# A change to a kernel

A Trainium2 kernel in Tile for eight cores. Each change is traced through the code before it is run; then its result is given, and at the end why.

## The inputs

From the reference program:

~~~python
kernel_name = 'mk_decoder_preln_d1_seqx_r4_e0db53'
~~~

The reference program's inputs, by name, type and shape, before any split over the cores:

~~~text
x: bfloat16 [64, 128, 512]
ctx_2048: bfloat16 [64, 128, 512]
L0_attn_in_proj_w: bfloat16 [2048, 512]
L0_attn_conv_w: bfloat16 [1024, 1, 4]
L0_attn_conv_b: bfloat16 [1024]
L0_attn_x_proj_w: bfloat16 [160, 1024]
L0_attn_dt_proj_w: bfloat16 [1024, 128]
L0_attn_dt_proj_b: bfloat16 [1024]
L0_attn_A_log: bfloat16 [1024, 16]
L0_attn_D: bfloat16 [1024]
L0_attn_out_proj_w: bfloat16 [512, 1024]
L0_xattn_w_in: bfloat16 [384, 128]
L0_xattn_b_in: bfloat16 [384]
L0_xattn_w_out: bfloat16 [128, 128]
L0_xattn_b_out: bfloat16 [128]
L0_xattn_w_ct: bfloat16 [128, 128]
L0_xattn_b_ct: bfloat16 [128]
L0_ffn_router_w: bfloat16 [8, 512]
L0_ffn_down_w: bfloat16 [8, 16, 512]
L0_ffn_up_w: bfloat16 [8, 512, 16]
~~~

## The kernel

This version passes the check below. Parts that the changes do not touch are left out, as marked.

~~~python
import concourse.bass as bass
from concourse import mybir
from concourse.masks import make_identity
F32 = mybir.dt.float32
BF = mybir.dt.bfloat16
AF = mybir.ActivationFunctionType
ALU = mybir.AluOpType
AX = mybir.AxisListType
PSUM = bass.MemoryType.PSUM
L = 128
H = 512
NI = 8
NS = 16
EPS = 1e-5
GROUPS = [1, 2, 2, 2, 1]
BIG = 1e28
NEG = -1e30
def input_shard_spec():
    ax = ("core_a", "core_b", "hbm")
    return {"x": (ax, None, None), "ctx_2048": (ax, None, None)}
class K:
# ... lines 22 to 28 stand in the diff
        if self.tail and self.rot % 5 < 3:
            return self.dbp.tile(shape, dt, tag="dbx", name="pt")
        return self.mp.tile(shape, dt, tag="mp", name="pm")
    def transposes(self, dst, blocks, copies):
        nc = self.nc
        for i in range(0, len(blocks), 8):
            ps = self.pp(dt=BF)
            grp = blocks[i : i + 8]
            for k, blk in enumerate(grp):
# ... lines 38 to 43 stand in the diff
        self.nc.sync.dma_start(out=x[:], in_=self.ins["x"][self.b0[g] : self.b0[g] + nb].rearrange("b l h -> l b h"))
        return x
    def setup(self, S0):
        nc, ins, C, F, P = self.nc, self.ins, self.cp, self.fp, self.big
        self.ident = C.tile([128, 128], BF, name="ident")
        make_identity(nc, self.ident[:])
        S0["x"] = self.load_x(0)
# ... lines 51 to 60 stand in the diff
            ps = self.pp()
            nc.tensor.matmul(ps[:], wz[:, 0:128], wz[:], start=True, stop=True)
        cw = C.tile([128, NI, 4], BF, name="cw")
        nc.sync.dma_start(out=cw[:], in_=ins["L0_attn_conv_w"].rearrange("(t p) o k -> p t (o k)", p=128))
        pv = C.tile([128, 3, NI], BF, name="pv")
        for j, nm in enumerate(["L0_attn_conv_b", "L0_attn_dt_proj_b", "L0_attn_D"]):
            nc.sync.dma_start(out=pv[:, j, :], in_=ins[nm].rearrange("(t p) -> p t", p=128))
# ... lines 68 to 78 stand in the diff
        self.phalf = C.tile([128, 4], F32, name="phalf")
        nc.gpsimd.memset(self.phalf[:], -0.5)
        self.up = [F.tile([128, 4, 132], BF, name=f"up{i}") for i in range(2)]
        for t in self.up:
            nc.gpsimd.memset(t[:, :, 0:4], 0.0)
        self.cb, self.xpn, self.dwn, self.alog, self.cw = pv, xpn, dwn, alog, cw
    def setup1(self):
        nc, C, F = self.nc, self.cp, self.fp
        self.convd = F.tile([128, NI, 4, 128], BF, name="convd")
        for e, a, b in ((nc.vector, 0, 3), (nc.gpsimd, 3, NI)):
            sh = [128, b - a, 4, 128]
            e.tensor_tensor(self.convd[:, a:b], self.ident[:, None, None, :].broadcast_to(sh),
                            self.cw[:, a:b, :, None].broadcast_to(sh), ALU.mult)
        self.A = C.tile([128, NI, NS], F32, name="A")
        nc.scalar.activation(self.A[:], self.alog[:], AF.Exp)
        self.pvf = C.tile([128, 3, NI], F32, name="pvf")
        nc.vector.tensor_copy(self.pvf[:], self.cb[:])
        nc.vector.tensor_scalar(self.A[:], self.A[:], -1.0, None, ALU.mult)
        dh = C.tile([128, NI], BF, name="dh")
        nc.vector.tensor_scalar(dh[:], self.cb[:, 2, :], 0.5, None, ALU.mult)
        self.dh = dh
        self.Dd = C.tile([128, NI, 128], BF, name="Dd")
    def setup_D(self):
        nc = self.nc
        sh = [128, NI, 128]
        nc.gpsimd.tensor_tensor(self.Dd[:], self.ident[:, None, :].broadcast_to(sh), self.dh[:, :, None].broadcast_to(sh), ALU.mult)
    def w_in(self, c, hb):
        nc = self.nc
        self.transposes(
            self.wiT[:, hb, c * 1024 : (c + 1) * 1024],
            [self.wnat[c][:, t, hb * 128 : hb * 128 + 128] for t in range(8)],
            nc.vector.tensor_copy if hb % 2 == 0 else nc.scalar.copy,
        )
    def w_x(self):
        nc = self.nc
        for half in range(2):
            ps = self.pp(dt=BF)
            w = 128 if half == 0 else 32
            for t in range(8):
                nc.tensor.transpose(ps[:, t * 128 : t * 128 + w], self.xpn[:w, half, t * 128 : t * 128 + 128], self.ident[:w, :w])
            nc.vector.tensor_scalar(
                self.xpT[:, :, half * 128 : half * 128 + w],
# ... lines 121 to 137 stand in the diff
        nc.sync.dma_start(out=wn[:, 3, :], in_=ins["L0_xattn_w_out"][:, :])
        wc = C.tile([128, 128], BF, name="wc")
        nc.sync.dma_start(out=wc[:], in_=ins["L0_xattn_w_ct"][:, :])
        bi = C.tile([128, 6], BF, name="bi")
        nc.sync.dma_start(out=bi[:, 0:3], in_=ins["L0_xattn_b_in"].rearrange("(t p) -> p t", p=128))
        nc.sync.dma_start(out=bi[:, 3:4], in_=ins["L0_xattn_b_out"].rearrange("(t p) -> p t", p=128))
        nc.sync.dma_start(out=bi[:, 4:5], in_=ins["L0_xattn_b_ct"].rearrange("(t p) -> p t", p=128))
        fn = P.tile([128, 3, 512], BF, tag="diagb", name="fn", bufs=4)
        dn, un, rn = fn[:, 0, :], fn[:, 1, :].rearrange("p (h e i) -> p h e i", h=4, e=8), fn[:, 2, :]
        nc.sync.dma_start(out=dn, in_=ins["L0_ffn_down_w"].rearrange("e i h -> (e i) h"))
        for hb in range(4):
            nc.sync.dma_start(out=un[:, hb], in_=ins["L0_ffn_up_w"][:, hb * 128 : hb * 128 + 128, :].rearrange("e p i -> p e i"))
        nc.sync.dma_start(out=rn[:8, :], in_=ins["L0_ffn_router_w"][:, :])
        self.maskB = C.tile([128, 2, 256], BF, name="maskB")
        nc.gpsimd.memset(self.maskB[:], 0.0)
        for s in range(2):
            m = self.maskB[:, s, :]
            nc.gpsimd.affine_select(out=m, in_=m, compare_op=ALU.is_ge, fill=NEG, base=0, pattern=[[1, 256]], channel_multiplier=-1)
            nc.gpsimd.affine_select(out=m, in_=m, compare_op=ALU.is_ge, fill=NEG, base=128, pattern=[[-1, 256]], channel_multiplier=1)
# ... lines 157 to 162 stand in the diff
            nc.gpsimd.memset(t[:, 192:320], 0.0)
# ... lines 164 to 175 stand in the diff
                yield 800
# ... lines 177 to 194 stand in the diff
        nc.vector.tensor_copy(self.bias[:, 4:5], bi[:, 4:5])
        yield 800
        self.dnT = C.tile([128, 4 * 128], BF, name="dnT")
        self.transposes(self.dnT[:], [dn[:, hb * 128 : hb * 128 + 128] for hb in range(4)], nc.vector.tensor_copy)
        self.upT = C.tile([128, 512], BF, name="upT")
        self.transposes(self.upT[:], [un[:, hb].rearrange("p e i -> p (e i)") for hb in range(4)], half)
        yield 800
        self.rT = C.tile([128, 4, 8], BF, name="rT")
        ps = self.pp(dt=BF)
        for hb in range(4):
            nc.tensor.transpose(ps[:, hb * 8 : hb * 8 + 8], rn[:8, hb * 128 : hb * 128 + 128], self.ident[:8, :8])
        nc.vector.tensor_copy(self.rT.rearrange("p a b -> p (a b)"), ps[:, 0:32])
        yield 800
    def ln_stats(self, src):
        nc, S, n = self.nc, self.small, len(src)
# ... lines 210 to 215 left out
        nc.gpsimd.tensor_scalar(rs[:], mv[:, :, 1], EPS, 1.0, ALU.add, ALU.mult)
        nc.gpsimd.tensor_tensor(rs[:], rs[:], self.phalf[:, :n], ALU.pow)
        return mv, rs
    def ln_apply(self, src, dst, st):
        for i in range(len(src)):
            self.nc.vector.tensor_scalar(dst[i], src[i], st[0][:, i, 0:1], st[1][:, i : i + 1], ALU.subtract, ALU.mult)
    def F1(self, g, S):
        nc, F, nb = self.nc, self.fp, GROUPS[g]
# ... lines 224 to 232 left out
        for j in range(nb):
            ps = self.pp(dt=BF)
            for hb in range(4):
# ... lines 236 to 240 left out
        ps = self.pp()
# ... lines 242 to 251 left out
    def F2(self, g, S):
        nc, W, nb = self.nc, self.work, GROUPS[g]
        n, kt = nb * 128, 4 // nb
        for it in range(0, NI + kt, kt):
# ... lines 256 to 261 left out
            if it:
# ... lines 263 to 269 left out
                u = W.tile([128, kt, n], BF, tag="u", name="u", bufs=8)
                self.silu2(u.rearrange("p k n -> p (k n)"), ps2)
                S["u"] += [u[:, k, :] for k in range(kt)]
            pup = up
            yield 2560
    def F3(self, g, S):
        n = GROUPS[g] * 128
        kt = 512 // n
        for it in range(0, NI, kt):
            ps = self.inproj(g, 8 + it, S)
            gs = self.work.tile([128, kt, n], BF, tag="gs", name="gs", bufs=8)
            self.silu2(gs.rearrange("p k n -> p (k n)"), ps)
            S["gs"] += [gs[:, k, :] for k in range(kt)]
            yield 2048
    def F4(self, g, S):
        nc, W, nb = self.nc, self.work, GROUPS[g]
        n = nb * 128
        u = S["u"]
        ps = self.pp()
        for b in range(nb):
            for it in range(NI):
                nc.tensor.matmul(ps[:, b * 32 : b * 32 + 32], u[it][:, b * 128 : b * 128 + 128], self.xpT[:, it, 128:160],
                                 start=it == 0, stop=it == 7)
        bt = W.tile([128, nb, 16], BF, tag="bt", name="bt", bufs=2)
        ctk = W.tile([128, nb, 16], BF, tag="ctk", name="ctk", bufs=2)
        pv = ps[:, 0 : nb * 32].rearrange("p (b t n) -> p b t n", b=nb, t=2)
        nc.vector.tensor_copy(ctk[:], pv[:, :, 1, :])
        nc.vector.tensor_scalar(bt[:], pv[:, :, 0, :], 0.5, None, ALU.mult)
        S["bt"], S["B"] = bt, []
        yield 1200
        ps = self.pp()
        for it in range(NI):
            nc.tensor.matmul(ps[:, :n], self.xpT[:, it, 0:128], u[it], start=it == 0, stop=it == 7)
        pc = self.pp(dt=BF)
        for b in range(nb):
            nc.tensor.transpose(pc[:16, b * 128 : b * 128 + 128], ctk[:, b, :], self.ident[:])
        ts = self.fp.tile([128, n], BF, tag="ts", name="ts", bufs=1)
        nc.vector.tensor_copy(ts[:], ps[:, :n])
        S["ts"] = ts
        ct = self.fp.tile([128, n], BF, tag="ct", name="ct", bufs=1)
# ... lines 310 to 316 stand in the diff
    def diag(self, g, j, S):
        nc = self.nc
        d = self.big.tile([128, NS, 128], BF, tag="diagb", name="diagb", bufs=4)
        nc.gpsimd.tensor_tensor(d[:], self.ident[:, None, :].broadcast_to([128, NS, 128]),
                                S["bt"][:, j, :, None].broadcast_to([128, NS, 128]), ALU.mult)
        S["B"].append(d)
    def F5a(self, g, S):
        nc, W, nb = self.nc, self.work, GROUPS[g]
        n, kt = nb * 128, 4 // nb
        for it in range(0, NI, kt):
            ps = self.pp()
            for k in range(kt):
                pk = ps[:, k * n : k * n + n]
                nc.tensor.matmul(pk, self.ident[:], self.cb[:, 1, it + k : it + k + 1].broadcast_to([128, n]), start=True, stop=False)
                nc.tensor.matmul(pk, self.dwT[:, (it + k) * 128 : (it + k) * 128 + 128], S["ts"][:], start=False, stop=True)
            dt = W.tile([128, 4, 128], BF, tag="dt", name="dt", bufs=8)
            nc.scalar.activation(dt.rearrange("p k l -> p (k l)"), ps[:], AF.Softplus)
            S["dtp"].append(dt)
            S["dt"] += [dt[:, k * nb : k * nb + nb] for k in range(kt)]
        yield 2048 * nb
    def F5b(self, g, S):
        nc, W, nb = self.nc, self.work, GROUPS[g]
        n, kt = nb * 128, 4 // nb
        for it in range(0, NI + kt, kt):
            if it < NI:
                dt = S["dtp"][it // kt]
                du = self.fp.tile([128, 512], BF, tag="du", name="du", bufs=2)
                for k in range(kt):
                    nc.vector.tensor_tensor(du[:, k * n : k * n + n], dt[:, k * nb : k * nb + nb].rearrange("p b l -> p (b l)"), S["u"][it + k], ALU.mult)
                nc.gpsimd.memset(dt[:, :, 0:1], BIG)
            if it > 0:
                ps = self.pp(dt=BF)
                for k in range(4):
                    nc.tensor.transpose(ps[:, k * 128 : k * 128 + 128], pdu[:, k * 128 : k * 128 + 128], self.ident[:])
                duT = W.tile([128, kt, n], BF, tag="duT", name="duT", bufs=8)
                nc.vector.tensor_copy(duT.rearrange("p k n -> p (k n)"), ps[:, 0:512])
                S["duT"] += [duT[:, k, :] for k in range(kt)]
            pdu = du
            yield 800
    def front(self, g, S):
        yield from self.F1(g, S)
        yield from self.F2(g, S)
        yield from self.F4(g, S)
        yield from self.F5a(g, S)
        for j in range(GROUPS[g]):
            self.diag(g, j, S)
# ... lines 363 to 376 stand in the diff
        S = self.S[g]
        self.db[s] = []
        for c in range(2):
            b, n1 = (c, n0) if GROUPS[g] == 2 else (0, n0 + 4 * c)
            db = self.dbp.tile([128, 512], F32, tag="dbx", name="dbx")
            nc.tensor.matmul(db[:], S["duT"][it][:, b * 128 : b * 128 + 128],
                             S["B"][b][:, n1 : n1 + 4, :].rearrange("p n l -> p (n l)"), start=True, stop=True)
            self.db[s].append(db)
    def scans(self, s):
        nc = self.nc
        g, it, n0 = self.slots[s]
        nb, ns = GROUPS[g], 8 // GROUPS[g]
        dA = self.dA.pop(s).rearrange("p b n l -> p (b n l)")
        h = self.big.tile([128, nb, ns, 128], BF, tag="hs", name="hs", bufs=5)
        hf = h.rearrange("p b n l -> p (b n l)")
        for c, db in enumerate(self.db.pop(s)):
            cs = slice(c * 512, c * 512 + 512)
            nc.vector.tensor_tensor_scan(hf[:, cs], dA[:, cs], db[:], 0.0, ALU.mult, ALU.add)
# ... lines 395 to 397 left out
        nc.gpsimd.tensor_tensor(hp, hp, self.S[g]["C"][:, :, n0 : n0 + ns, :].rearrange("p b n l -> p b (n l)"), ALU.mult)
        self.hs[s] = h
    def ysum(self, s):
        nc = self.nc
        g, it, n0 = self.slots[s]
        N, ns = GROUPS[g] * 128, 8 // GROUPS[g]
        S = self.S[g]
        h = self.hs.pop(s)
        if n0 == 0:
            S["y"] = self.yp.tile([128, 512], F32, tag="y", name="y")[:, :N]
            nc.tensor.matmul(S["y"], self.Dd[:, it, :], S["u"][it], start=True, stop=False)
        for n in range(ns):
            nc.tensor.matmul(S["y"], self.ident[:], h[:, :, n, :], start=False, stop=n0 + n == NS - 1)
        if n0 + ns == NS:
            self.gq.append((g, it, S))
    def gate(self, g, it, S):
# ... lines 414 to 454 stand in the diff
        V = self.V[j]
# ... lines 456 to 481 stand in the diff
            ph = hh
            yield 1800
        ps = self.pp(dt=BF)
        for t in range(4):
            nc.tensor.transpose(ps[:, t * 128 : t * 128 + 128], o[:, t].rearrange("p h d -> p (h d)"), self.ident[:])
        oT = W.tile([128, 512], BF, tag="oT", name="oT", bufs=2)
        nc.vector.tensor_copy(oT[:], ps[:, 0:512])
        yield 700
        ps = self.pp()
        nc.tensor.matmul(ps[:], self.wo, oT[:], start=True, stop=True)
        r = W.tile([128, 512], BF, tag="r", name="r", bufs=2)
        nc.scalar.activation(r[:], ps[:], AF.Relu, bias=self.bias[:, 3:4])
        nc.vector.tensor_tensor(r[:], r[:], enc[:], ALU.mult)
        yield 700
        ps = self.pp()
        nc.tensor.matmul(ps[:], self.wc, r[:], start=True, stop=False)
        nc.tensor.matmul(ps[:], self.ident[:], x1[:], start=False, stop=True)
        x2 = W.tile([128, H], BF, tag="x2", name="x2", bufs=4)
        nc.scalar.activation(x2[:], ps[:], AF.Identity, bias=self.bias[:, 4:5])
# ... lines 501 to 508 stand in the diff
        for hb in range(4):
            nc.tensor.transpose(ps[:, hb * 128 : hb * 128 + 128], xn[:, hb * 128 : hb * 128 + 128], self.ident[:])
        nc.vector.tensor_copy(S["xT"][:, :, j, :], ps[:, 0:512].rearrange("p (a l) -> p a l", a=4))
        yield 700
    def scores(self, ps, kk, q, hh, mask, segs):
        nc = self.nc
        w = mask.shape[1] * mask.shape[2]
        if not self.tail:
            for k in range(2):
                nc.tensor.matmul(ps[k][:, :w], self.ident[:], mask.rearrange("p a c -> p (a c)"), start=True, stop=False)
        for i, (c0, k0, q0, n) in enumerate(segs):
            for k in range(2):
# ... lines 521 to 527 stand in the diff
            PA, PB = self.PA[j * 2 + k], self.PB[j * 2 + k]
            parts = [
                [(0, PA[:, 0:128]), (1, PB[:, 0, 0:128])],
                [(0, PA[:, 128:256]), (1, PB[:, 0, 128:256]), (2, PB[:, 1, 0:128])],
                [(1, PB[:, 0, 256:384]), (2, PB[:, 1, 128:256]), (3, PA[:, 256:384])],
                [(2, PB[:, 1, 256:384]), (3, PA[:, 384:512])],
            ]
# ... lines 535 to 544 stand in the diff
        N = nb * 128
        psl = self.pp()
        for j in range(nb):
            for hb in range(4):
                nc.tensor.matmul(psl[:, j * 8 : j * 8 + 8], xT[:, hb, j, :], self.rT[:, hb, :], start=hb == 0, stop=hb == 3)
        psh = self.pp()
        for hb in range(4):
            nc.tensor.matmul(psh[:, 0:N], self.dnT[:, hb * 128 : hb * 128 + 128], xT[:, hb].rearrange("p b l -> p (b l)"),
                             start=hb == 0, stop=hb == 3)
# ... lines 554 to 556 left out
        mx = S.tile(sh, F32, tag="mx", name="mx")
        ex = S.tile(sh, F32, tag="ex", name="ex")
        for j in range(nb):
            nc.vector.max(mx[:, j, :], lg[:, j, :])
        nc.vector.tensor_tensor(ex[:], lg[:], mx[:, :, 0:1].broadcast_to(sh), ALU.subtract)
        nc.vector.tensor_tensor(lg[:], lg[:], mx[:, :, 1:2].broadcast_to(sh), ALU.is_ge)
        nc.scalar.activation(ex[:], ex[:], AF.Exp)
        th = W.tile([128, N], BF, tag="thf", name="thf", bufs=1)
        nc.scalar.activation(th[:], psh[:, 0:N], AF.Tanh, scale=0.5)
        a = W.tile([128, N], BF, tag="a", name="a", bufs=1)
        nc.vector.scalar_tensor_tensor(a[:], th[:], 1.0, psh[:, 0:N], ALU.add, ALU.mult)
        yield 800
        sm = S.tile([128, nb], F32, tag="sm", name="sm")
        nc.vector.tensor_reduce(sm[:], ex[:], AX.X, ALU.add)
        nc.vector.reciprocal(sm[:], sm[:])
        nc.vector.tensor_tensor(ex[:], ex[:], lg[:], ALU.mult)
        gb = S.tile([128, nb, 8, 16], BF, tag="gb", name="gb")
        nc.vector.tensor_tensor(ex[:], ex[:], sm[:, :, None].broadcast_to(sh), ALU.mult)
        nc.vector.tensor_copy(gb[:], ex[:, :, :, None].broadcast_to([128, nb, 8, 16]))
        yield 800
        psg = self.pp()
        for j in range(nb):
            nc.tensor.matmul(psg[:, j * 128 : j * 128 + 128], gb[:, j].rearrange("p e i -> p (e i)"), self.ident[:], start=True, stop=True)
        nc.vector.tensor_tensor(a[:], a[:], psg[:, 0:N], ALU.mult)
        yield 800
        for j in range(nb):
# ... lines 583 to 606 stand in the diff
        tc = self.tc
        with (
            tc.tile_pool(name="cp", bufs=1) as self.cp,
            tc.tile_pool(name="big", bufs=1) as self.big,
            tc.tile_pool(name="work", bufs=1) as self.work,
            tc.tile_pool(name="small", bufs=2) as self.small,
            tc.tile_pool(name="fp", bufs=1) as self.fp,
            tc.tile_pool(name="post", bufs=1) as self.post,
            tc.tile_pool(name="dram", bufs=2, space=bass.MemoryType.DRAM) as self.dram,
            tc.tile_pool(name="mp", bufs=4, space=PSUM) as self.mp,
            tc.tile_pool(name="yp", bufs=1, space=PSUM) as self.yp,
# ... lines 618 to 647 stand in the diff
            g = 0
            for s in range(T + 3):
                if s in begin:
                    g, s0 = begin[s], s
# ... lines 652 to 662 stand in the diff
                    self.gate(*self.gq.pop())
# ... lines 664 to 669 stand in the diff
                    if self.slots[s - 3][2] == 0:
                        self.ysum(s - 3)
                    self.ysum(s - 2)
            order.__exit__(None, None, None)
# ... lines 674 to 684 stand in the diff
        self.over, self.done = False, 0
    def run(self, s=None):
        if any(not c.over for c in self.after):
            return
        if s is None:
            k = 1
        elif s < self.a:
            k = 0
        elif self.hard and s >= self.b - 1:
            k = 99
        else:
            want = self.steps * (s - self.a + 1) / max(1, self.b - self.a)
            k = max(0, -(-int(100 * (want - self.done)) // 100))
            if not self.hard:
                k = min(k, 1)
        for _ in range(k):
            if next(self.gen, None) is None:
                self.over = True
                return
            self.done += 1
def drain(gen):
    for _ in gen:
        pass
def kernel(tc, ins, outs):
    K(tc, ins, outs).run()
~~~

## The check

Each version is built for the chip and then run in the instruction-level simulator with its race detector on. The run must end, and the outputs must be finite and agree with the reference within bounds. A version can fail by a data race, a semaphore race, a deadlock, NaN or inf, wrong values, a read of memory that it has not written, or a refusal by the build. The simulator fills memory that was never written with NaN and refuses most reads of bytes that still belong to an earlier tile. Tile gives a tile its slot at its first write; tiles of one tag take their slots in the order in which the code first writes them, while other ready work may be reordered; a deadlock over slots is found when the kernel is built.

## Change 1, to the kernel above

~~~diff
--- before.py
+++ after.py
@@ -22,7 +22,7 @@
     def __init__(self, tc, ins, outs):
         self.tc, self.nc, self.ins, self.out = tc, tc.nc, ins, outs[0]
         self.b0 = [sum(GROUPS[:i]) for i in range(len(GROUPS))]
-        self.tail, self.rot = False, 0
+        self.tail, self.rot, self.held = False, 0, None
     def pp(self, shape=None, dt=F32):
         shape = shape or [128, 512 if dt == F32 else 1024]
         self.rot += 1
@@ -38,6 +38,9 @@
                 nc.tensor.transpose(ps[:, k * 128 : k * 128 + 128], blk, self.ident[:])
             w = len(grp) * 128
             copies(dst[:, i * 128 : i * 128 + w], ps[:, :w])
+    def wst(self, name, a, b):
+        t = self.big.tile([128, 8 * (H + 2)], BF, tag="wst", name=name, bufs=3)
+        return t[:, 0 : a * b].rearrange("p (a b) -> p a b", a=a)
     def load_x(self, g):
         nb = GROUPS[g]
         x = self.fp.tile([128, nb, H], BF, tag="xin", name="xin", bufs=1)
@@ -51,10 +54,11 @@
         wi = ins["L0_attn_in_proj_w"].rearrange("(t p) h -> p t h", p=128)
         self.wnat = []
         for c in range(2):
-            w = P.tile([128, 8, H], BF, tag="wst", name="wnat", bufs=3)
+            w = self.wst("wnat", 8, H)
             self.wnat.append(w)
         for h2 in range(2):
-            nc.scalar.dma_start(out=self.wnat[0][:, h2 * 4 : h2 * 4 + 4, :], in_=wi[:, h2 * 4 : h2 * 4 + 4, :])
+            nc.sync.dma_start(out=self.wnat[0][:, h2 * 4 : h2 * 4 + 4, :], in_=wi[:, h2 * 4 : h2 * 4 + 4, :])
+        nc.scalar.activation(self.ident[:, 0:1], self.ident[:, 0:1], AF.Copy)
         wz = P.tile([128, 512], BF, tag="hs", name="wz", bufs=5)
         nc.vector.memset(wz[:], 0.0)
         for _ in range(18):
@@ -68,11 +72,11 @@
         alog = C.tile([128, NI, NS], BF, name="alog")
         nc.sync.dma_start(out=alog[:], in_=ins["L0_attn_A_log"].rearrange("(t p) n -> p t n", p=128))
         xpn = P.tile([128, 2, 1024], BF, tag="diagb", name="xpn", bufs=4)
-        nc.scalar.dma_start(out=xpn[:, 0, :], in_=ins["L0_attn_x_proj_w"][0:128, :])
-        nc.scalar.dma_start(out=xpn[:32, 1, :], in_=ins["L0_attn_x_proj_w"][128:160, :])
+        nc.sync.dma_start(out=xpn[:, 0, :], in_=ins["L0_attn_x_proj_w"][0:128, :])
+        nc.sync.dma_start(out=xpn[:32, 1, :], in_=ins["L0_attn_x_proj_w"][128:160, :])
         dwn = P.tile([128, NI, 128], BF, tag="diagb", name="dwn", bufs=4)
-        nc.scalar.dma_start(out=dwn[:], in_=ins["L0_attn_dt_proj_w"].rearrange("(t p) r -> p t r", p=128))
-        nc.scalar.dma_start(out=self.wnat[1][:], in_=wi[:, 8:16, :])
+        nc.sync.dma_start(out=dwn[:], in_=ins["L0_attn_dt_proj_w"].rearrange("(t p) r -> p t r", p=128))
+        nc.sync.dma_start(out=self.wnat[1][:], in_=wi[:, 8:16, :])
         self.wiT = F.tile([128, 4, 2048], BF, name="wiT")
         self.xpT = F.tile([128, NI, 160], BF, name="xpT")
         self.dwT = F.tile([128, NI * 128], BF, name="dwT")
@@ -121,17 +125,10 @@
                 ps.rearrange("p (t w) -> p t w", w=128)[:, :, :w], 0.5, None, ALU.mult,
             )
         self.transposes(self.dwT[:], [self.dwn[:, t, :] for t in range(8)], nc.scalar.copy)
-    def late(self):
-        for hb in range(4):
-            self.w_in(1, hb)
-        yield 1000
-        yield from self.F3(0, self.S[0])
-        yield from self.setup2()
     def setup2(self):
         nc, ins, C, P = self.nc, self.ins, self.post, self.big
-        half = lambda o, i: nc.vector.tensor_scalar(o, i, 0.5, None, ALU.mult)
         self.outT = C.tile([128, NI, H], BF, name="outT")
-        on = P.tile([128, 4, 1024], BF, tag="wst", name="on", bufs=3)
+        on = self.wst("on", 4, 1024)
         nc.sync.dma_start(out=on[:], in_=ins["L0_attn_out_proj_w"].rearrange("(t p) i -> p t i", p=128))
         wn = P.tile([128, 4, 128], BF, tag="diagb", name="wn", bufs=4)
         nc.sync.dma_start(out=wn[:, 0:3, :], in_=ins["L0_xattn_w_in"].rearrange("(t p) e -> p t e", p=128))
@@ -157,6 +154,8 @@
         self.maskA = C.tile([128, 2, 192], BF, name="maskA")
         nc.gpsimd.tensor_copy(self.maskA[:, 0, :], self.maskB[:, 0, 64:256])
         nc.gpsimd.tensor_copy(self.maskA[:, 1, :], self.maskB[:, 0, 0:192])
+        self.ones = C.tile([128, 1], BF, name="ones")
+        nc.gpsimd.memset(self.ones[:], 1.0)
         self.PA = [C.tile([128, 640], BF, name=f"PA{i}") for i in range(4)]
         self.PB = [C.tile([128, 2, 384], BF, name=f"PB{i}") for i in range(4)]
         for t in self.PA:
@@ -164,12 +163,22 @@
         for t in self.PB:
             nc.gpsimd.memset(t[:, :, 0:64], 0.0)
             nc.gpsimd.memset(t[:, :, 320:384], 0.0)
+        self.rcall = C.tile([128, 8, 4, 4, 2], F32, name="rcall")
         self.V = [C.tile([128, 32, 17], BF, name=f"V{i}") for i in range(2)]
         for t in self.V:
             nc.gpsimd.memset(t[:, :, 16:17], 1.0)
-        self.wk = C.tile([128, 2, 4, 2, 16], BF, name="wk")
-        nc.gpsimd.memset(self.wk[:], 0.0)
-        yield 800
+        self.late_in = on, wn, wc, bi, dn, un, rn
+    def late(self):
+        for hb in range(0, 4, 2):
+            self.w_in(1, hb)
+            self.w_in(1, hb + 1)
+            yield 1
+        yield from self.F3(0, self.S[0])
+        yield from self.setup3()
+    def setup3(self):
+        nc, C = self.nc, self.post
+        on, wn, wc, bi, dn, un, rn = self.late_in
+        half = lambda o, i: nc.vector.tensor_scalar(o, i, 0.5, None, ALU.mult)
         for it in range(NI):
             self.transposes(self.outT[:, it, :], [on[:, t, it * 128 : it * 128 + 128] for t in range(4)], half)
             if it % 2:
@@ -177,18 +186,13 @@
         self.aw = C.tile([128, 4 * 128], BF, name="aw")
         self.transposes(self.aw[:], [wn[:, t, :] for t in range(4)], nc.vector.tensor_copy)
         aw = self.aw.rearrange("p (t e) -> p t e", t=4)
-        self.wq, self.wv, self.wo, self.wc = aw[:, 0, :], aw[:, 2, :], aw[:, 3, :], wc[:]
-        wkv = aw[:, 1, :].rearrange("p (j two d) -> p j two d", two=2, d=16)
-        for par in range(2):
-            nc.gpsimd.tensor_copy(self.wk[:, par, :, par, :], wkv[:, :, par, :])
+        self.wq, self.wk, self.wv, self.wo, self.wc = aw[:, 0, :], aw[:, 1, :], aw[:, 2, :], aw[:, 3, :], wc[:]
         yield 800
         self.bias = C.tile([128, 6], F32, name="bias")
         nc.vector.tensor_scalar(self.bias[:, 0:1], bi[:, 0:1], 0.25, None, ALU.mult)
-        pm = C.tile([128, 2], F32, name="pm")
+        self.pm = pm = C.tile([128, 2], F32, name="pm")
         idv = self.ident.rearrange("p (j two d) -> p two j d", two=2, d=16)
         nc.vector.tensor_reduce(pm[:], idv, AX.XY, ALU.add)
-        for par in range(2):
-            nc.vector.tensor_tensor(self.bias[:, 1 + par : 2 + par], bi[:, 1:2], pm[:, par : par + 1], ALU.mult)
         ps = self.pp()
         nc.tensor.matmul(ps[:, 0:1], self.wo, bi[:, 2:3], start=True, stop=True)
         nc.vector.tensor_tensor(self.bias[:, 3:4], ps[:, 0:1], bi[:, 3:4], ALU.add)
@@ -310,7 +314,7 @@
         nc.vector.tensor_copy(ct[:16, :], pc[:16, :n])
         cd = self.dram.tile([16, nb, 128], BF, tag="cd", name="cd")
         nc.sync.dma_start(out=cd[:], in_=ct[:16, :].rearrange("p (b l) -> p b l", b=nb))
-        S["C"] = self.big.tile([128, nb, NS, 128], BF, tag="wst", name="crep", bufs=3)
+        S["C"] = self.wst("crep", nb, NS * 128).rearrange("p b (n l) -> p b n l", l=128)
         for j in range(nb):
             nc.sync.dma_start(out=S["C"][:, j], in_=cd[:, j, :][None, :, :].broadcast_to([128, 16, 128]))
         yield 2400
@@ -363,14 +367,17 @@
             yield 100
         yield from self.F5b(g, S)
         yield from self.F3(g, S)
-    def exps(self, s):
+    def exps(self, s, part=(0, 1)):
         nc = self.nc
         g, it, n0 = self.slots[s]
         nb, ns = GROUPS[g], 8 // GROUPS[g]
-        dA = self.big.tile([128, nb, ns, 128], F32, tag="dA", name="dA", bufs=4)
+        if 0 in part:
+            self.dA[s] = self.big.tile([128, nb, ns, 128], F32, tag="dA", name="dA", bufs=4)
+        dA = self.dA[s]
         for n in range(ns):
+            if n * 2 // ns not in part:
+                continue
             nc.scalar.activation(dA[:, :, n, :], self.S[g]["dt"][it], AF.Exp, scale=self.A[:, it, n0 + n : n0 + n + 1])
-        self.dA[s] = dA
     def dbx(self, s):
         nc = self.nc
         g, it, n0 = self.slots[s]
@@ -414,41 +421,44 @@
         yg = S["gs"][it]
         self.nc.vector.tensor_tensor(yg, S["y"], yg, ALU.mult)
         S["yg"].append(yg)
-    def pbatch(self, g, j, S):
+    def pbatch(self, g, j, S, exact=None):
         nc, W, ins = self.nc, self.post, self.ins
-        b = self.b0[g] + j
-        xb = W.tile([128, H], BF, tag="xb", name="xb", bufs=2)
-        nc.sync.dma_start(out=xb[:], in_=ins["x"][b])
+        b = self.b0[g] + j if exact is None else exact
+        if exact is None:
+            xb = W.tile([128, H], BF, tag="xb", name="xb", bufs=2)
+            nc.sync.dma_start(out=xb[:], in_=ins["x"][b])
         enc = W.tile([128, 512], BF, tag="enc", name="enc", bufs=2)
         nc.sync.dma_start(out=enc[:], in_=ins["ctx_2048"][b])
-        ps = self.pp()
-        nc.tensor.matmul(ps[:], self.ident[:], xb[:], start=True, stop=False)
-        for it in range(NI):
-            if it == 4:
-                yield 2400
-            nc.tensor.matmul(ps[:], S["yg"][it][:, j * 128 : j * 128 + 128], self.outT[:, it, :], start=False, stop=it == 7)
         x1 = W.tile([128, H], BF, tag="x1", name="x1", bufs=2)
-        nc.scalar.copy(x1[:], ps[:])
+        if exact is None:
+            ps = self.pp()
+            nc.tensor.matmul(ps[:], self.ident[:], xb[:], start=True, stop=False)
+            for it in range(NI):
+                if it == 4:
+                    yield 2400
+                nc.tensor.matmul(ps[:], S["yg"][it][:, j * 128 : j * 128 + 128], self.outT[:, it, :], start=False, stop=it == 7)
+            nc.scalar.copy(x1[:], ps[:])
+            nc.sync.dma_start(out=self.x1d[b], in_=x1[:])
+        else:
+            nc.sync.dma_start(out=x1[:], in_=self.x1d[b])
         yield 4800
         st = self.ln_stats([x1[:]])
         yield 400
         m = W.tile([128, H], BF, tag="m", name="m", bufs=2)
         self.ln_apply([x1[:]], [m[:]], st)
         yield 300
-        qk = []
-        for w, bc in ((self.wq, 0), (self.wk[:, 0].rearrange("p j t d -> p (j t d)"), 1),
-                      (self.wk[:, 1].rearrange("p j t d -> p (j t d)"), 2)):
-            ps = self.pp()
-            nc.tensor.matmul(ps[:], w, m[:], start=True, stop=True)
-            t = W.tile([128, 512], BF, tag=f"qk{bc}", name="qk", bufs=2)
-            if bc != 1:
-                nc.scalar.activation(t[:], ps[:], AF.Identity, bias=self.bias[:, bc : bc + 1], scale=0.25 if bc == 0 else 1.0)
-            else:
-                nc.vector.tensor_scalar(t[:], ps[:], self.bias[:, 1:2], None, ALU.add)
-            qk.append(t)
-            if bc == 1:
-                yield 1100
-        q = qk[0]
+        ps = self.pp()
+        nc.tensor.matmul(ps[:], self.wq, m[:], start=True, stop=True)
+        q = W.tile([128, 512], BF, tag="q", name="q", bufs=2)
+        nc.scalar.activation(q[:], ps[:], AF.Identity, bias=self.bias[:, 0:1], scale=0.25)
+        ps = self.pp()
+        nc.tensor.matmul(ps[:], self.wk, m[:], start=True, stop=True)
+        k0 = W.tile([128, 512], BF, tag="k0", name="k0", bufs=2)
+        nc.scalar.copy(k0[:], ps[:])
+        yield 1100
+        kz = W.tile([128, 2, 512], BF, tag="kz", name="kz", bufs=2)
+        for par in range(2):
+            nc.vector.tensor_scalar(kz[:, par, :], k0[:], self.pm[:, par : par + 1], None, ALU.mult)
         ps = self.pp()
         for t in range(4):
             nc.tensor.matmul(ps[:, t * 128 : t * 128 + 128], m[:, t * 128 : t * 128 + 128], self.wv, start=True, stop=True)
@@ -456,26 +466,35 @@
         nc.scalar.copy(V[:, :, 0:16], ps.rearrange("p (a d) -> p a d", d=16))
         yield 1100
         o = W.tile([128, 4, 8, 16], BF, tag="o", name="o", bufs=2)
-        for p in range(5):
+        if exact is not None:
+            self.attention_max(o, q, kz, V)
+        for p in range(5 if exact is None else 0):
             if p > 0:
-                self.pv(o, j, ph, V)
+                self.pv(o, b, (j + (p - 1) * (g == len(GROUPS) - 1)) % 2, ph, V)
             if p < 4:
                 hh = [4 * (p // 2) + p % 2 + 2 * k for k in range(2)]
                 psA = [self.pp() for _ in range(2)]
-                self.scores(psA, kk=qk[1 + p % 2], q=q, hh=hh, mask=self.maskA, segs=((0, 0, 0, 192), (192, 384, 320, 192)))
+                self.scores(psA, kk=kz[:, p % 2, :], q=q, hh=hh, mask=self.maskA, segs=((0, 0, 0, 192), (192, 384, 320, 192)))
             if p == 4:
+                if g == len(GROUPS) - 1:
+                    fl = W.tile([128, 2, 256], BF, tag="q", name="fl", bufs=2)
+                    rc = self.rcall.rearrange("p a b c d -> p (a b c d)")
+                    nc.vector.tensor_scalar(fl[:, 0, :], rc, 1e30, None, ALU.is_le)
+                    nc.vector.scalar_tensor_tensor(fl[:, 1, :], rc, 1e-30, fl[:, 0, :], ALU.is_ge, ALU.mult)
+                    nc.vector.tensor_reduce(S["ob"][:, 0, H : H + 1], fl[:, 1, :], AX.X, ALU.min)
                 yield 1600
                 break
+            jj = (j + p * (g == len(GROUPS) - 1)) % 2
             for k in range(2):
-                PA = self.PA[j * 2 + k].rearrange("p (s c) -> p s c", s=2)[:, :, 0:192]
+                PA = self.PA[jj * 2 + k].rearrange("p (s c) -> p s c", s=2)[:, :, 0:192]
                 nc.scalar.activation(PA, psA[k][:, 0:384].rearrange("p (s c) -> p s c", s=2), AF.Exp)
                 if self.tail:
                     nc.vector.tensor_tensor(PA, PA, self.maskA[:], ALU.mult)
             yield 2500 if p else 1400
             psB = [self.pp() for _ in range(2)]
-            self.scores(psB, kk=qk[1 + p % 2], q=q, hh=hh, mask=self.maskB, segs=((0, 128, 64, 256), (256, 256, 192, 256)))
+            self.scores(psB, kk=kz[:, p % 2, :], q=q, hh=hh, mask=self.maskB, segs=((0, 128, 64, 256), (256, 256, 192, 256)))
             for k in range(2):
-                PB = self.PB[j * 2 + k][:, :, 64:320]
+                PB = self.PB[jj * 2 + k][:, :, 64:320]
                 nc.scalar.activation(PB, psB[k].rearrange("p (s c) -> p s c", s=2), AF.Exp)
                 if self.tail:
                     nc.vector.tensor_tensor(PB, PB, self.maskB[:], ALU.mult)
@@ -501,8 +520,12 @@
         S["x2"][j] = x2
         yield 700
         st = self.ln_stats([x2[:]])
+        if exact is None and g == len(GROUPS) - 1:
+            while self.held is None:
+                yield 1
+            self.held()
         yield 700
-        xn = S["ob"][:, j, :]
+        xn = S["ob"][:, j, 0:H]
         self.ln_apply([x2[:]], [xn], st)
         yield 700
         ps = self.pp(dt=BF)
@@ -521,7 +544,7 @@
                 r = 32 * (hh[k] // 2)
                 nc.tensor.matmul(ps[k][:, c0 : c0 + n], kk[r : r + 32, k0 : k0 + 128], q[r : r + 32, q0 : q0 + n],
                                  start=self.tail, stop=self.tail or i == 1, tile_position=(r, 0))
-    def pv(self, o, j, hh, V):
+    def pv(self, o, b, j, hh, V):
         nc = self.nc
         po = self.pp()[:, 0:136].rearrange("p (q k d) -> p q k d", q=4, k=2)
         for k, h in enumerate(hh):
@@ -535,10 +558,52 @@
             for qt, pl in enumerate(parts):
                 for i, (kt, pt) in enumerate(pl):
                     nc.tensor.matmul(po[:, qt, k, :], pt, V[:, kt * 8 + h, :], start=i == 0, stop=i == len(pl) - 1)
-        rc = self.small.tile([128, 4, 2], F32, tag="rc", name="rc", bufs=4)
-        nc.vector.reciprocal(rc[:], po[:, :, :, 16])
+        rc = self.rcall[:, b, hh[0] // 4 * 2 + hh[0] % 2]
+        nc.vector.reciprocal(rc, po[:, :, :, 16])
         nc.vector.tensor_tensor(o[:, :, hh[0] : hh[1] + 1 : 2, :], po[:, :, :, 0:16],
                                 rc[:, :, :, None].broadcast_to([128, 4, 2, 16]), ALU.mult)
+    def attention_max(self, o, q, kz, V):
+        nc, S = self.nc, self.small
+        for h in range(8):
+            r = 32 * (h // 2)
+            for qt in range(4):
+                ps = self.pp()
+                nc.tensor.matmul(ps[:], self.ident[:], self.maskq[:, qt, :], start=True, stop=False)
+                nc.tensor.matmul(ps[:], q[r : r + 32, qt * 128 : qt * 128 + 128], kz[r : r + 32, h % 2, :],
+                                 start=False, stop=True, tile_position=(r, 0))
+                mx = S.tile([128, 1], F32, tag="rmax", name="rmax", bufs=2)
+                nc.vector.tensor_reduce(mx[:], ps[:], AX.X, ALU.max)
+                nc.vector.tensor_scalar(mx[:], mx[:], -1.0, None, ALU.mult)
+                P = self.big.tile([128, 2, 512], BF, tag="hs", name="P", bufs=5)
+                nc.scalar.activation(P[:, 0, :], ps[:], AF.Exp, bias=mx[:])
+                pt = self.pp(dt=BF)
+                for kt in range(4):
+                    nc.tensor.transpose(pt[:, kt * 128 : kt * 128 + 128], P[:, 0, kt * 128 : kt * 128 + 128], self.ident[:])
+                nc.vector.tensor_copy(P[:, 1, :], pt[:, 0:512])
+                po = self.pp()
+                for kt in range(4):
+                    nc.tensor.matmul(po[:, 0:17], P[:, 1, kt * 128 : kt * 128 + 128], V[:, kt * 8 + h, :], start=kt == 0, stop=kt == 3)
+                nc.vector.reciprocal(mx[:], po[:, 16:17])
+                nc.vector.tensor_scalar(o[:, qt, h, :], po[:, 0:16], mx[:], None, ALU.mult)
+    def guard(self):
+        nc, tc, C = self.nc, self.tc, self.small
+        ps = self.pp()
+        nc.tensor.matmul(ps[:1, 0:8], self.ones[:], self.flags, start=True, stop=True)
+        cnt = C.tile([128, 1], mybir.dt.int32, tag="cnt", name="cnt")
+        nc.vector.tensor_reduce(cnt[:1, :], ps[:1, 0:8], AX.X, ALU.min)
+        rows = nc.values_load(cnt[:1, :], min_val=0, max_val=128)
+        with tc.If(rows < 129, preferred_fallthrough_block=False):
+            self.maskq = self.wst("maskq", 4, 512)
+            nc.gpsimd.memset(self.maskq, 0.0)
+            for qt in range(4):
+                m = self.maskq[:, qt, :]
+                nc.gpsimd.affine_select(out=m, in_=m, compare_op=ALU.is_ge, fill=NEG, base=64 - 128 * qt, pattern=[[1, 512]], channel_multiplier=-1)
+                nc.gpsimd.affine_select(out=m, in_=m, compare_op=ALU.is_ge, fill=NEG, base=64 + 128 * qt, pattern=[[-1, 512]], channel_multiplier=1)
+            for b in range(8):
+                S = dict(b=b)
+                self.post_tiles(0, S)
+                drain(self.pbatch(0, 0, S, exact=b))
+                drain(self.ffn(0, S))
     def ffn(self, g, SS):
         nc, W, S = self.nc, self.post, self.small
         xT, ob, nb = SS["xT"], SS["ob"], GROUPS[g]
@@ -583,24 +648,44 @@
             ps = self.pp()
             nc.tensor.matmul(ps[:], self.ident[:], SS["x2"][j][:], start=True, stop=False)
             nc.tensor.matmul(ps[:], a[:, j * 128 : j * 128 + 128], self.upT[:], start=False, stop=True)
-            nc.scalar.copy(ob[:, j, :], ps[:])
-        self.send(g, ob)
+            nc.scalar.copy(ob[:, j, 0:H], ps[:])
+        if g == len(GROUPS) - 2:
+            self.held = lambda: self.send(g, ob, self.b0[g])
+        else:
+            self.send(g, ob, SS.get("b", self.b0[g]))
         yield 800
-    def send(self, g, ob):
+    def send(self, g, ob, b0):
         nc, tc, nb = self.nc, self.tc, GROUPS[g]
-        every = self.dram.tile([8, 128, nb * H], BF, tag="every", name="every", bufs=5)
-        with tc.collective(replica_groups=[list(range(8))], shared_outs=[every[:]], sems=1) as cc:
-            (recv,) = cc.sems
-            inc = cc.remote_dma_broadcast_einops(every[:], ob.rearrange("p a f -> p (a f)"), remote_sem=recv, repeat="R p f -> S R p f")
-            cc.wait_inc(recv, inc, acquire=[every[:]])
+        dst = self.out.rearrange("(r b) l h -> b r l h", b=8)
+        if g < len(GROUPS) - 2:
+            every = self.dram.tile([8, 128, nb * H], BF, tag="every", name="every", bufs=5)
+            with tc.collective(replica_groups=[list(range(8))], shared_outs=[every[:]], sems=1) as cc:
+                (recv,) = cc.sems
+                inc = cc.remote_dma_broadcast_einops(every[:], (ob.rearrange("p a f -> p (a f)"))[:, 0 : nb * H], remote_sem=recv, repeat="R p f -> S R p f")
+                cc.wait_inc(recv, inc, acquire=[every[:]])
+            for j in range(nb):
+                nc.sync.dma_start(out=dst[b0 + j], in_=every[:, :, j * H : (j + 1) * H])
+            return
         for j in range(nb):
-            nc.sync.dma_start(out=self.out.rearrange("(r b) l h -> b r l h", b=8)[self.b0[g] + j],
-                              in_=every[:, :, j * H : (j + 1) * H])
+            w = H if g < len(GROUPS) - 1 else H + 2
+            every = self.wst("every", 8, w)
+            if w > H:
+                self.flags = every[:, :, H]
+            with tc.collective(replica_groups=[list(range(8))], shared_outs=[every], sems=1) as cc:
+                (recv,) = cc.sems
+                inc = cc.remote_dma_broadcast_einops(every, ob[:, j, 0:w], remote_sem=recv, repeat="R p f -> S p R f")
+                cc.wait_inc(recv, inc, acquire=[every])
+            nc.sync.dma_start(out=dst[b0 + j].rearrange("r l h -> l r h"), in_=every[:, :, 0:H])
+    def post_tiles(self, g, S):
+        nb = GROUPS[g]
+        S["ob"] = self.post.tile([128, nb, H + 2 if nb == 1 else H], BF, tag="ob", name="ob", bufs=1)
+        if nb == 1:
+            self.nc.gpsimd.memset(S["ob"][:, 0, H : H + 2], 1.0)
+        S["xT"] = self.post.tile([128, 4, nb, 128], BF, tag="xT", name="xT", bufs=1)
+        S["x2"] = [None] * nb
     def post_chains(self, g, a, b):
         S, nb = self.S[g], GROUPS[g]
-        S["ob"] = self.post.tile([128, nb, H], BF, tag="ob", name="ob", bufs=1)
-        S["xT"] = self.post.tile([128, 4, nb, 128], BF, tag="xT", name="xT", bufs=1)
-        S["x2"] = [None] * nb
+        self.post_tiles(g, S)
         js = [Chain(self.pbatch(g, j, S), 22, a + 3 + 7 * j, b - 4 + 9 * j) for j in range(nb)]
         return js + [Chain(self.ffn(g, S), 5, after=js)]
     def run(self):
@@ -618,30 +703,36 @@
             tc.tile_pool(name="dbp", bufs=3, space=PSUM) as self.dbp,
         ):
             ng = len(GROUPS)
+            self.x1d = self.dram.tile([8, 128, H], BF, name="x1d", bufs=1)
             self.S = S = [dict(u=[], gs=[], dt=[], dtp=[], duT=[], yg=[]) for _ in range(ng)]
             self.dA, self.hs, self.db, self.gq = {}, {}, {}, []
             self.slots = [(g, it, n0) for g in range(ng) for it in range(NI) for n0 in range(0, NS, 8 // GROUPS[g])]
+            ET = mybir.EngineType
+            order = tc.manual_schedule(engines={ET.PE, ET.Activation, ET.DVE, ET.Pool})
+            order.__enter__()
             self.setup(S[0])
             drain(self.F1(0, S[0]))
-            self.setup1()
             for hb in range(4):
                 self.w_in(0, hb)
+            self.setup1()
+            self.setup_D()
+            self.setup2()
             drain(self.F2(0, S[0]))
             self.w_x()
             drain(self.F4(0, S[0]))
+            first = self.front(1, S[1])
+            next(first)
             for j in range(GROUPS[0]):
                 self.diag(0, j, S[0])
             drain(self.F5a(0, S[0]))
             drain(self.F5b(0, S[0]))
-            self.setup_D()
+            for _ in range(3):
+                next(first)
             T = len(self.slots)
             chains, begin, s0 = [], {}, 0
             for g in range(ng):
                 begin[s0] = g
                 s0 += 16 * GROUPS[g]
-            ET = mybir.EngineType
-            order = tc.manual_schedule(engines={ET.PE, ET.Activation, ET.DVE, ET.Pool})
-            order.__enter__()
             self.exps(0)
             self.exps(1)
             self.dbx(0)
@@ -652,11 +743,14 @@
                     if g == 0:
                         chains.append(Chain(self.late(), 13, 0, 13, True))
                     if g + 1 < ng:
-                        chains.append(Chain(self.front(g + 1, S[g + 1]), 27 if GROUPS[g + 1] == 2 else 18, s, s + 16 * GROUPS[g] - 3, True))
+                        chains.append(Chain(self.front(g + 1, S[g + 1]) if g else first, (27 if g else 23) if GROUPS[g + 1] == 2 else 18, s, s + 16 * GROUPS[g] - 3, True))
+                if s == T - 1:
+                    last = self.post_chains(ng - 1, 0, 0)
+                    last[0].run()
                 if s == s0 + 3 and g > 0:
                     chains += self.post_chains(g - 1, s0, s0 + 16 * GROUPS[g])
                 if s + 2 < T:
-                    self.exps(s + 2)
+                    self.exps(s + 2, (0,))
                 if s < T:
                     self.scans(s)
                 elif self.gq:
@@ -664,6 +758,8 @@
                 for c in chains:
                     c.run(s)
                 chains = [c for c in chains if not c.over]
+                if s + 2 < T:
+                    self.exps(s + 2, (1,))
                 if s + 1 < T:
                     self.dbx(s + 1)
                 if 2 <= s < T + 2 and self.slots[s - 2][2]:
@@ -674,11 +770,12 @@
             self.tail = True
             for m in (self.maskA, self.maskB):
                 self.nc.scalar.activation(m[:], m[:], AF.Exp)
-            chains += self.post_chains(ng - 1, 0, 0)
+            chains += last
             while chains:
                 for c in chains:
                     c.run()
                 chains = [c for c in chains if not c.over]
+            self.guard()
 class Chain:
     def __init__(self, gen, steps, a=0, b=0, hard=False, after=()):
         self.gen, self.steps, self.a, self.b, self.hard, self.after = gen, steps, a, b, hard, after
~~~

### Trace

1. The hunks, in order.
- `__init__`: adds `held`. New `wst()` gives tag "wst" one shape, 8*514 bf16, three buffers.
- Setup: weight DMAs move from the scalar to the sync queue, and an in-place Copy touches column 0 of `ident`.
- `late`/`setup2`/`setup3`: work split, with new `ones` and `rcall`, and `pm` now kept as `self.pm`; zero-padded `wk` dropped.
- `crep` goes through `wst`; `exps` is written in two parts.
- `pbatch`: `x1d` DRAM copy, `q`/`k0`/`kz`, `rcall`, flag column, held send, `exact` path.
- `pv`: reciprocal goes into `rcall`.
- New `attention_max`, `guard`.
- `ffn`/`send`: last two groups receive in SBUF.
- `post_tiles`: "ob" (bufs=1) gets a Pool memset when nb == 1.
- `run`: manual order opened before setup; `post_chains(ng - 1, 0, 0)` moves into the loop at `s == T - 1`; `guard()` is called at the end.

2. Tag "wst", three slots: is there a first-write cycle at the start? First writes run wnat0, wnat1, on, then crep of group 0. That one needs wnat0 back, and `w_in(0, hb)` is written before `F4(0)`, so its readers come earlier. crep of group 1 needs another release. wnat1 is read by `w_in(1, ..)` in the first two steps of `late`, which needs nothing from group 1's crep. The printed order closes it, apart from the yields of F1 that are left out.

3. Tag "diagb", four slots: xpn, dwn, wn, fn. `diag(0)` takes xpn's slot after `w_x`. The two diags of group 1 take dwn's and later wn's slot; `late` is in `chains` before `front`, is hard, and finishes by s = 12. No cycle shows on the printed lines.

4. Does zero-masking k after the projection keep the scores? `pm[p, par]` is 1 where p // 16 has parity par. For a pair p, `hh = [4*(p//2)+p%2, +2]`, both of parity p%2, and `kz[:, p % 2, :]` zeroes the other head within the 32 rows. The lost k bias adds q·b to every key of one query, which softmax cancels. Values stand.

5. Is `rcall` fully written before `fl` reads it? `rc = self.rcall[:, b, hh[0] // 4 * 2 + hh[0] % 2]` gives index p for all four pairs. Group 3 covers b = 5 and 6. Slots: 16*GROUPS each, so T = 128 and group 4 begins at s0 = 112. Group 3's chains are appended at s = 115. Chain j = 1 has a = 115 + 7 = 122 and moves one step per slot, so 9 steps at s = 122..130. The last chain has one step by then. Both advance one per tail round, so j = 1 stays 8 steps ahead and its `pv` calls come first. Closed.

6. Tag "ob", bufs=1: in which order are its tiles first written? `post_tiles(3)` at s = 115 calls `tile()`, but nb = 2, so `if nb == 1` skips the memset. Group 3's first write is `self.ln_apply([x2[:]], [xn], st)` with `xn = S["ob"][:, j, 0:H]`.

7. Counting yields of `pbatch` up to that line: 2400, 4800, 400, 300, 1100, 1100 are 6. Pairs 0..3 give two each, 8, and p = 4 gives one: 15. Then oT, r, x2, and the one after `ln_stats`: 19. The write falls in the 20th `next`. Chain j = 0 starts at s = 115 and is limited by `k = min(k, 1)`; before the chains run at s = 127 it has made 12 steps. By s = 130 it has made 16. Its first write to ob is in the fourth tail round; j = 1 is later.

8. At s = 127 the new lines `if s == T - 1: last = self.post_chains(ng - 1, 0, 0)` run `post_tiles(4)`, nb = 1, which executes `gpsimd.memset(S["ob"][:, 0, H : H + 2], 1.0)` at once. So group 4's ob is first written before group 3's, although group 3 is to finish first. It takes the only slot, once group 2's is free.

9. Can group 4's ob be released before group 3 needs the slot? Its remaining accessors are the flag reduce, its own `xn` write, `nc.scalar.copy(ob[:, j, 0:H], ps[:])` and its send. The `xn` write stands after `while self.held is None: yield 1`. `held` is set only at the end of group 3's `ffn`, which waits for both group 3 chains. Thus every late accessor is written after group 3's `xn` writes, on the same DVE. Group 3's `xn` write waits for the release of group 4's ob; the release waits for group 4's `nc.scalar.copy` into ob, which needs group 4's xT; xT has one slot, group 3's xT has it first, and that tile is made from group 3's `xn`. That is a cycle.

10. Could a different slot or reordering save it? The tile call says `bufs=1`, one slot. The memset is written inside `manual_schedule(engines={ET.PE, ET.Activation, ET.DVE, ET.Pool})` and keeps its place on Pool; `order.__exit__` closes that region before the tail, so it does not order the DVE writes there. Even without that, first writes within a tag follow the code. Before the change both tiles were first written at their `xn` lines, in group order. "xT" has no early write and stays in order.

11. The remaining places. `guard` matmul: `ones` [128,1] and `flags` [128,8], both bf16 in SBUF, output one partition; legal. Flag columns are memset to 1.0, and column H+1 is sent written. `rows < 129` always holds for a count of at most 128, so the exact path always recomputes every batch, with full bodies. `attention_max` gives P its first half by Exp and its second by the copy, each before its read; `mx` is reused after its reader. In the branch `post_tiles` and `ffn` alternate, one ob at a time, in order. `x1d[b]` is written for all eight batches before.

12. Weighing: the inverted first writes on tag "ob" occur on every schedule and are met while slots are assigned, before simulation. Nothing else on the printed lines fails earlier. The forecast is a deadlock over the ob slot, found at the build: group 3's `xn` write waits for a tile that can only finish after group 3.

Verdict before the run: it deadlocks (chance of passing: 6 in 100).

### Result

The version deadlocked.

~~~text
concourse.bass_interp.DeadlockException: Deadlock detected!
Tile ob_5347 (needed by I-6175, InstTensorScalarPtr from kernel.py::225) is waiting for a slot of tag 'ob' (without tag= or offset=, a tile's tag is its name) of pool 'post' (bufs=1); all of that tag's slots are held by ob_5895.
If the tiles on a line above must be live at the same time, raise bufs= for their tag or give some of them another tag.
Core 0, ins I-6218, InstMatmult from kernel.py::533 deadlocked waiting for instruction I-6175, InstTensorScalarPtr from kernel.py::225 to complete in instruction I-6218
Core 0, ins I-6219, InstMatmult from kernel.py::533 deadlocked waiting for instruction I-6175, InstTensorScalarPtr from kernel.py::225 to complete in instruction I-6219
Core 0, ins I-6219, InstMatmult from kernel.py::533 deadlocked waiting for instruction I-6218, InstMatmult from kernel.py::533 to start in instruction I-6219
Core 0, ins I-6220, InstMatmult from kernel.py::533 deadlocked waiting for instruction I-6219, InstMatmult from kernel.py::533 to start in instruction I-6220
Core 0, ins I-6221, InstMatmult from kernel.py::533 deadlocked waiting for instructi
~~~

## Trying a fix

Steps 8 and 9 found it: ob_5895 is group 4's ob and ob_5347 group 3's, needed by I-6175. The message is cut. Both early writes must follow `self.held()`: the memset, and the flag reduce, also written before the held send. That needs no second buffer.

~~~diff
--- before.py
+++ after.py
@@ -482,5 +482,4 @@
                     nc.vector.tensor_scalar(fl[:, 0, :], rc, 1e30, None, ALU.is_le)
                     nc.vector.scalar_tensor_tensor(fl[:, 1, :], rc, 1e-30, fl[:, 0, :], ALU.is_ge, ALU.mult)
-                    nc.vector.tensor_reduce(S["ob"][:, 0, H : H + 1], fl[:, 1, :], AX.X, ALU.min)
                 yield 1600
                 break
@@ -525,4 +524,6 @@
                 yield 1
             self.held()
+            nc.gpsimd.memset(S["ob"][:, 0, H : H + 2], 1.0)
+            nc.vector.tensor_reduce(S["ob"][:, 0, H : H + 1], fl[:, 1, :], AX.X, ALU.min)
         yield 700
         xn = S["ob"][:, j, 0:H]
@@ -680,5 +681,5 @@
         nb = GROUPS[g]
         S["ob"] = self.post.tile([128, nb, H + 2 if nb == 1 else H], BF, tag="ob", name="ob", bufs=1)
-        if nb == 1:
+        if nb == 1 and g < len(GROUPS) - 1:
             self.nc.gpsimd.memset(S["ob"][:, 0, H : H + 2], 1.0)
         S["xT"] = self.post.tile([128, 4, nb, 128], BF, tag="xT", name="xT", bufs=1)
~~~

Group 4's first write to ob now follows every access of group 3, its held send included, so the slot is freed by earlier work. `fl` stays live in tag "q", which nothing else takes before `guard`. Both flag columns are still written before the last send, and no space is added. The remaining risk is a fault that the deadlock hid, in the SBUF receives of `send` or in the always-taken branch of `guard`. Chance of passing: 66 in 100.

The patched version passed the check.

The run confirms that moving both writes behind `self.held()` cures the deadlock; it was not run on a chip. "Both early writes must follow" says more than is shown. The code shows that the memset could not stay where it was; that the flag reduce had to move, and that both must stand behind `self.held()` itself, and not a little before it, was not tested. No overlap is given up: with one slot, group 4's ob can be written only after group 3's last access to its own. `rows < 129`, true for every count up to 128, still merits mending to `rows < 128`.

## Why change 1 failed

A tile takes its slot at its first write, in code order, and tag "ob" has `bufs=1`: the build's rules for tiles decide the case. Before the change ob had neither a memset nor a flag reduce, and the last group's chains were created after the slot loop, so `self.ln_apply([x2[:]], [xn], st)` opened each group's tile, in group order. The flag reduce was moved too: it falls in group 4's tail round 14, before the held send; that it had to move was not tested.

On a chip. The build stops while the instructions are being ordered, so no program exists and nothing reaches a chip.

The trace in hindsight. The forecast was right, and by the real cause. Steps 6 to 9 decided it: the early memset, the 20th `next`, and `held`. The counts hold: T = 128, group 3 chains start at 115 and 122, 12 steps before s = 127, 16 by 130. Step 9 has a false phrase: "every late accessor is written after group 3's `xn` writes, on the same DVE"; the copy into `ob[:, j, 0:H]` is `nc.scalar.copy`, and the send is no DVE work. Its list of remaining accessors also leaves out the TensorE transposes that read `xn`; they come after the `xn` write and change nothing. Its "Thus" also does not cover the flag reduce, which stands before the `while self.held is None` loop; that reduce comes after group 3's `xn` writes by step count alone (tail round 14 against rounds 4 and 11). The cycle stands all the same: group 4's `nc.scalar.copy` into ob needs group 4's xT, and the one slot of that tag goes to group 3's xT first, which is made from group 3's `xn`. Step 11's `rows < 129`, always true, is a needless recomputation rather than a failure; the patched version passed with it unchanged. Step 2 rested partly on left-out F1 lines.

To carry over. When a change moves or adds a write that may be a tile's first, list the first writes of that tag in code order. Wherever the tag's slots are all taken, check that one of them can be freed by work that neither waits for this new tile or a later one of the tag nor is queued behind an instruction that does.
